# A change to a kernel

A Trainium2 kernel in raw Bass. Each change is traced through the code before it is run; then its result is given, and at the end why.

## The inputs

From the reference program:

~~~python
kernel_name = 'mk_macaron_d2_jaxref_r8_782ae7'
~~~

The reference program's inputs, by name, type and shape:

~~~text
L0_attn_hidden_states: float32 [1, 1024, 256]
L0_attn_Wq: float32 [256, 256]
L0_attn_Wk: float32 [256, 256]
L0_attn_Wv: float32 [256, 256]
L0_attn_Wo: float32 [256, 256]
L0_attn_learnable_bias: float32 [32, 128]
L0_attn_softmax_offset: float32 [32]
L0_ffn_gate_cp: float32 [2033]
L0_ffn_up_cp: float32 [2033]
L0_ffn_down_cp: float32 [2033]
L1_attn_w_q: float32 [256, 2048]
L1_attn_w_kv: float32 [256, 1024]
L1_attn_w_dense: float32 [2048, 256]
L1_ffn_w_gate_up: float32 [2048, 256]
L1_ffn_w_proj: float32 [256, 1024]
~~~

## The kernel

This version passes the check below. Parts that the changes do not touch are left out, as marked.

~~~python
import struct
from contextlib import ExitStack
import numpy as np
import concourse.bass as bass
from concourse import mybir
F32 = mybir.dt.float32
F32R = mybir.dt.float32r
BF16 = mybir.dt.bfloat16
F16 = mybir.dt.float16
U8 = mybir.dt.uint8
U32 = mybir.dt.uint32
ALU = mybir.AluOpType
ACT = mybir.ActivationFunctionType
AX_X = mybir.AxisListType.X
P = 128
S = 1024
D = 256
TB = S // P
KT = D // P
HALF = 512
# ... lines 21 to 27 left out
H0 = 32
D0 = D // H0
BAND = 128
GH = 4
NG = H0 // GH
QK_ROWS = 72
ROWS = 96
STRIP_ROWS = 32
SEQ = 3 * BAND
STRIP = SEQ - STRIP_ROWS
H1 = 16
GR = 4
DH = 128
# ... lines 41 to 46 left out
SEG_ROWS = 32
def spline_grid():
    t = np.linspace(0.0, NCTRL - 1.0, NW, dtype=np.float64)
    i = np.clip(np.floor(t).astype(np.int64), 0, NCTRL - 2)
    first = i[::P]
# ... lines 52 to 58 left out
def shape_constants():
    first, f0, in_next = spline_grid()
# ... lines 61 to 76 left out
    hi = round12(basis)
    lo = round12(basis - hi)
# ... lines 79 to 82 left out
    half = D0 // 2
# ... lines 84 to 93 left out
def control_rows():
    first, _, _ = spline_grid()
    row = np.arange(SEG_ROWS)
# ... lines 97 to 100 left out
def build(nc, a):
    ctx = ExitStack()
    with ctx:
        def sem(name):
            return ctx.enter_context(nc.semaphore(name))
# ... lines 106 to 115 left out
        with ExitStack() as named:
            bank = [named.enter_context(nc.psum_tensor(f"bank{i}", [P, HALF], F32))[:, :] for i in range(8)]
        pair = [ctx.enter_context(nc.psum_tensor(f"pair{i}", [P, 2 * HALF], F32)) for i in range(4)]
        keep = Zone(16512)
        X = keep("X", [P, TB, D], F32)
# ... lines 121 to 127 left out
        flipb = keep("flipb", [ROWS, STRIP_ROWS], BF16)
# ... lines 129 to 145 left out
        assert za.at <= zone_z
# ... lines 147 to 163 left out
        assert z.at <= 229344, z.at
# ... lines 165 to 169 left out
        gcR = z("gcR", [ROWS, 3, NCHUNK], F32R)
        assert z.at <= zone_f
        z = Zone(zone_q)
        btab = z("btab", [ROWS, 2 * P], F32)
        btabR = z("btabR", [ROWS, 2 * P], F32R)
        mask_in = z("mask_in", [P, NCHUNK // 4], U32)
# ... lines 176 to 186 stand in the diff
        zone_kt = z.at
        KT3 = z("KT3", [P, 3, GH, S], BF16)
        QT0 = z("QT0", [P, GH, S], BF16)
        zone_v = z.at
        V32 = z("V32", [P, 2, TB, GH, 32], F32)
        WOA = z("WOA", [P, 2, KT, D], F32R)
        MX = z("MX", [P, NG, TB, GH, 3], F32)
        assert z.at <= zone_f
        V9 = z("V9", [P, TB, H0, D0], F32)
        stripS = z("stripS", [P, GH, HALF], F32)
        stripT = z("stripT", [ROWS, 2, GH, STRIP], BF16)
# ... lines 198 to 202 left out
        offb = z("offb", [P, H0], F32)
# ... lines 204 to 214 left out
        assert z.at <= 229344, z.at
        q_keep = Zone(zone_w)("q_keep", [P, 6, QN], BF16)
        q_dram = nc.dram_tensor("q_dram", (6, P, QN), BF16, kind="Internal").ap()
# ... lines 218 to 227 left out
        WQK = z("WQK", [P, 2, KT, 2, D], F32R)
        WV = z("WV", [P, 2, KT, D], F32R)
        assert z.at <= zone_kt + 6 * GH * S
        rope = Zone(zone_v)("rope", [P, 2, S], F32)
        qk_dram = nc.dram_tensor("qk_dram", (2, 3, D0, H0, S), BF16, kind="Internal").ap()
        def queries(g):
            return QT2[:, g % 3 - 1, :, :] if g % 3 else QT0[:, :, :]
# ... lines 235 to 245 left out
        assert z.at <= 229344, z.at
# ... lines 247 to 249 left out
        for name in ("cst_in ident_in cst pool_cst off_in sp_mask_dn sp_gc sp_gp sp_gh sp_g2 sp_gl sp_gt sp_bt sp_mask sp_a sp_b sp_pred sp_hi sp_lo ln_stats ln_aggr "
                     "ln_veps ln_rstd ln_xn ln_tr ln_hi ln_lo x_new gate up silu h hhi hlo down ot yt sq sqa rs rms_v "
                     "rms_r wa_in wa_hi wa_lo rope_in qk_mm v_mm rt1 rt2 p_hi p_r1 p_mid p_lo p_lo_d pads v9 vst m_tr m_ev s1 s1_max m_ops "
                     "eo s2 seq_in seq_ops seq_out s2_exp pv acc_ev otr on wo_mm den quant_in q_out q_in q_sums q_signs q_abs_ q_ops q_tr q_ev w1_hi "
                     "w1_lo k_mm k_hi k_lo qp qp_hi qp_lo sc sc_mx sc_nm sc_exp tp tp_hi tp_lo pv1 rec_ pn ct_hi ct_lo "
                     "dn dn_acc fin_tr out").split():
            s[name] = sem(name)
        w0_in = [sem(f"w0_in{i}") for i in range(3)]
        xh_in = [sem(f"xh_in{i}") for i in range(2)]
        strip_s = [sem(f"strip_s{i}") for i in range(GH)]
        qk_in = [sem(f"qk_in{i}") for i in range(3)]
        qk_out = [sem(f"qk_out{i}") for i in range(2)]
# ... lines 262 to 267 stand in the diff
        NORM_AFTER = [1, 3, 4, None]
        AT_SUMS, AT_BACK, AT_ADD, AT_STATS, AT_APPLY, AT_TURN = MT + 3, MT + 4, MT + 4, MT + 5, MT + 6, MT + 7
        QUANT_BANKS = [6, 7, 0, 1, 2, 3]
        QUANT_OPS = 8
# ... lines 272 to 274 left out
        PIECES = [(0, slice(0, NCHUNK // 2)), (1, slice(0, NCHUNK // 2)), (0, slice(NCHUNK // 2, NCHUNK)), (1, slice(NCHUNK // 2, NCHUNK)),
                  (2, slice(0, NCHUNK))]
        AHEAD = 4
        CHUNKS_AT = {0: [4, 5], 1: [6, 7], 2: [8], 3: [9], 4: [10], 5: [11]}
        def chunks_in(f, t):
            return CHUNKS_AT.get(t, []) if f == 0 else []
# ... lines 281 to 284 left out
        def chunk_before(j):
            return {4: 2, 5: 3, 6: 4, 7: 5, 8: 6, 9: 8, 10: 9, 11: 10}.get(j)
        def count_chunks(pieces):
            return max(CHUNKS.index(p) for p in pieces) + 1
        PASSES2 = ((0, 0), (0, 1))
        TILES1 = []
        for ib in range(TB):
            j0 = max(0, (ib + 1) * P - HALF)
            TILES1.append((ib, 0, j0, (ib + 1) * P - j0))
# ... lines 294 to 300 stand in the diff
            return at_look1[(g, h, N1 - 1)] + 1
        def tiles2(jb):
            return [(b, max(b * HALF, jb * P), (b + 1) * HALF - max(b * HALF, jb * P)) for b in range(2) if jb * P < (b + 1) * HALF]
        def score_tiles(jb):
            out = []
            for b, i0, ni in reversed(tiles2(jb)):
                out += [(b, i0, ni, (0, 1))] if 2 * ni <= HALF else [(b, i0, ni, (0,)), (b, i0, ni, (1,))]
# ... lines 308 to 331 stand in the diff
        RING += [("o", NG - 1, 0), ("o", NG - 1, 1)]
# ... lines 333 to 342 stand in the diff
                elif kind == "m":
                    eng.wait_ge(s["m_ev"], 2 * n + h + 1)
                else:
                    eng.wait_ge(s["on"], 2 * n + h + 1)
        M_OPS = 6
        UNITS = ((1, 0), (0, 0), (1, 1), (0, 1))
        def unit_pair(u):
            return pair[(2, 3, 0, 1)[u]]
        STEPS = H1 * TB
        RT = []
        ORDER = [7, 0, 6, 1, 5, 2, 4, 3]
        def block_of(n):
            return ORDER[n % TB]
        KV = [(kind, 2 * j + half if kind == "k" else 4 * half + j) for half in range(2) for kind in "kv" for j in range(4)]
        Q_FIRST = 14
        def kv_bank(t):
            return bank[(4 if t < 8 else 0) + t % 4]
        def kv_part(t, part):
            kind, i = KV[t]
            return KH1[:, part, i // 2, HALF * (i % 2):HALF * (i % 2 + 1)] if kind == "k" else VH1[:, part, i, :]
# ... lines 363 to 387 left out
        def count_rt(use):
            return sum(1 for u in RT[:at_rt[use] + 1] if u[0] == use[0])
        def rt_bank(use):
            return bank[(4, 5, 3)[at_rt[use] % 3]]
        def wait_rt_bank(eng, use):
            i = at_rt[use] - 3
            if i >= 0:
                eng.wait_ge(s[{"t": "tp_lo", "q": "qp_lo", "d": "dn_acc"}[RT[i][0]]], count_rt(RT[i]))
        block = ctx.enter_context(nc.Block())
        @block.sync
        def _(sp):
# ... lines 399 to 405 left out
            sp.dma_start(mask_in[:, :], a["c_mask_in"]).then_inc(s["sp_mask"], 16)
            sp.dma_start(cprow[:, 2, :], a["cp"][2]).then_inc(w0_in[2], 16)
            sp.dma_start(X[:, 4:8, :], xv[:, 4:8, :]).then_inc(xh_in[1], 16)
            sp.dma_start(mask_dn[:, :], a["c_mask_dn"]).then_inc(s["sp_mask_dn"], 16)
# ... lines 410 to 437 stand in the diff
                sp.dma_start(dst, parts[:, u, q, :, :]).then_inc(qk_out[half], 16)
            def load_heads(g, cols, done):
                heads = slice(GH * g, GH * (g + 1))
                to_q = queries(g)
                for r in range(3):
                    src = qk_dram[1, :, :, heads, cols].rearrange("a j h t -> (a j) h t")
                    sp.dma_start(KT3[24 * r:24 * (r + 1), g % 3, :, cols], src).then_inc(done, 16)
                    n = D0 * (3 - r)
                    src = qk_dram[0, r:3, :, heads, cols].rearrange("a j h t -> (a j) h t")
                    sp.dma_start(to_q[24 * r:24 * r + n, :, cols], src).then_inc(done, 16)
                    if r:
                        src = qk_dram[0, 0:r, :, heads, cols].rearrange("a j h t -> (a j) h t")
                        sp.dma_start(to_q[24 * r + n:24 * (r + 1), :, cols], src).then_inc(done, 16)
            def load_group(g):
# ... lines 452 to 457 left out
                load_heads(g, slice(0, S), qk_in[g % 3])
            def quant_load(c):
                if c < 4:
                    src = a["w_gu"][4 * P * c:4 * P * (c + 1), :].rearrange("(b p) d -> p b d", p=P)
                    sp.dma_start(q_raw[:, :].rearrange("p (b d) -> p b d", b=4), src).then_inc(s["quant_in"], 16)
# ... lines 463 to 469 left out
                if g == 7:
                    sp.wait_ge(s["q_out"], 16 * 6)
                    sp.dma_start(q_keep[:, :, :], q_dram.rearrange("c p n -> p c n")).then_inc(s["q_in"], 16)
            def maxima_rows(g, half):
# ... lines 474 to 482 stand in the diff
                    for u in (2 * half, 2 * half + 1):
                        sp.wait_ge(s[done], u + 1)
                        write_part(u, q)
                for u, done, n in (((0, "p_lo_d", 1), (1, "p_lo_d", 2)), ((2, "p_lo", 1), (3, "p_lo_d", 3)))[half]:
                    sp.wait_ge(s[done], n)
                    write_part(u, 2)
# ... lines 489 to 499 stand in the diff
                    load_group(g + 2)
                if g + 1 < NG:
                    strips_second(g + 1)
                quant_turns(g)
                for half in range(2):
                    for h in range(2 * half, 2 * half + 2):
                        if g + 2 < NG:
                            strip_first(GH * (g + 2) + h)
# ... lines 508 to 510 left out
                    if g + 1 < NG:
                        maxima_rows(g + 1, half)
            sp.wait_ge(s["x_new"], 2 * TB)
            for c in range(5):
                if c >= 2:
                    sp.wait_ge(s["w1_lo"], c - 1)
                src = [a["w_dense"][0:8 * P, :].rearrange("(e p) n -> p e n", p=P), a["w_dense"][8 * P:16 * P, :].rearrange("(e p) n -> p e n", p=P),
# ... lines 518 to 521 left out
                elif c < 2:
                    dst = dst.rearrange("p (e n) -> p e n", e=8)
                sp.dma_start(dst, src).then_inc(raw_in[c % 2], 16)
# ... lines 525 to 530 left out
        def _(pool):
# ... lines 532 to 636 left out
            for m in range(STEPS):
                pool.wait_ge(s["rec_"], m + 1)
                rows = P1[:, m % 3, 0:P * (block_of(m) + 1)]
# ... lines 640 to 643 left out
        def _(act):
            def copy(out, in_):
                return act.activation(out, in_, ACT.Copy)
            def chunk_high(j):
                m, c = CHUNKS[j]
                act.wait_ge(s["sp_pred"], j + 1)
                copy(W0[:, m, 0, HALF * c:HALF * (c + 1)], bank[chunk_banks(j)[0]]).then_inc(s["sp_hi"], 1)
# ... lines 651 to 657 left out
            def coefficients_third(i):
                m, cols = PIECES[i]
                copy(gcR[2 * SEG_ROWS:ROWS, m, cols], cprow[:, m, cols]).then_inc(s["sp_g2"], 1)
            def transposed(i, halves=(0, 1)):
                for b in range(2 * halves[0], 2 * halves[-1] + 2):
                    act.wait_ge(s["ln_tr"], 4 * i + b + 1)
                    copy(lnH[:, b % 2, HALF * (b // 2):HALF * (b // 2 + 1)], bank[b]).then_inc(s["ln_hi"], 1)
            def finish(f, tc):
                act.wait_ge(s["down"], 2 * MT * f + MT * (tc + 1))
                for hh in range(2):
                    copy(OT[:, hh, HALF * tc:HALF * (tc + 1)], bank[2 * tc + hh]).then_inc(s["ot"], 1)
            def ffn(f, side=None):
                base, g = 2 * MT * f, f - 2
                n = NORM_AFTER[f]
                for t in range(2 * MT + 1):
                    if t < 2 * MT:
# ... lines 674 to 676 left out
                        act.activation(sil[:, t % 2, :], bank[4 + t % 2], ACT.Silu).then_inc(s["silu"], 1)
# ... lines 678 to 697 left out
            def attention_weights(i):
                if i == 0:
                    act.wait_ge(s["wa_in"], 16)
                src = wa_raw[:, :, D * i:D * (i + 1)]
                if i < 2:
                    src = src.rearrange("p k (h j) -> p k j h", h=H0)
                    dst = WQK[:, 0, :, i, :].rearrange("p k (j h) -> p k j h", h=H0)
                    act.activation(dst, src, ACT.Copy, scale=(D0 ** -0.5, 1.0)[i]).then_inc(s["wa_hi"], 1)
                else:
                    copy((WV, WOA)[i - 2][:, 0, :, :], src).then_inc(s["wa_hi"], 1)
            def qkv():
                act.wait_ge(s["seq_out"], 16)
                for half in range(2):
                    if half == 0:
                        transposed(TR_OF_SUB[1], (1,))
                    for u in (2 * half, 2 * half + 1):
                        act.wait_ge(s["rt2"], 2 * u + 2)
                        copy(parts[:, u, 0, :, :], rt[:, u, :, :]).then_inc(s["p_hi"], 1)
                    for u in (2 * half, 2 * half + 1):
                        act.wait_ge(s["p_r1"], u + 1)
                        copy(parts[:, u, 1, :, :], rt[:, u, :, :]).then_inc(s["p_mid"], 1)
                for i in range(TB // 2):
                    act.wait_ge(s["v_mm"], i + 1)
                    copy(V9[:, 2 * i:2 * i + 2, :, :].rearrange("p t h d -> p (t h d)"), bank[4 + i]).then_inc(s["v9"], 1)
            def maxima(g, half):
                act.wait_ge(s["m_tr"], 2 * g + half + 1)
                if g:
                    act.wait_ge(m_in[half], 32 * g)
                copy(MT3[:, half, :], ring_bank(("m", g, half)).bitcast(BF16)[0:3 * GH // 2, :]).then_inc(s["m_ev"], 1)
                act.wait_ge(s["m_ops"], M_OPS * (2 * g + half + 1))
                if g >= 2:
                    act.wait_ge(s["den"], 4 * (g - 2) + 3)
                heads = slice(2 * half, 2 * half + 2)
                act.activation(EO[:, g % 2, :, heads], mt[2][:, :, heads], ACT.Exp).then_inc(s["eo"], 1)
            def attention():
                for half in range(2):
                    maxima(0, half)
                for g in range(NG):
                    for st in range(2 * TB):
                        jb, h0 = st // 2, 2 * (st % 2)
                        for k, (b, i0, ni, hs) in enumerate(score_tiles(jb)):
                            i2 = at_s2(g, jb, h0, k)
# ... lines 740 to 743 left out
                            src = bank[2 + i2 % 3][:, 0:len(hs) * ni].rearrange("p (h n) -> p h n", h=len(hs))
                            act.activation(PT[:, jb % 2, h0 + hs[0]:h0 + hs[-1] + 1, o:o + ni], src, ACT.Exp).then_inc(s["s2_exp"], 1)
                        if st == 0 and g:
                            outputs(g - 1)
                        use = turn(g, st)
                        if use and use[0] == "m":
                            maxima(use[1], use[2])
                        if st == ABS_STEP and g < 6:
# ... lines 752 to 755 left out
            def outputs(g):
# ... lines 757 to 759 left out
                for b in range(2):
                    copy(oS[:, HALF * b:HALF * (b + 1)], bank[6 + b]).then_inc(s["acc_ev"], 1)
# ... lines 762 to 768 left out
            def quant_out(c):
                act.wait_ge(s["q_tr"], c + 1)
                src = bank[QUANT_BANKS[c]].bitcast(BF16)
                if c < 4:
                    copy(WGU1[:, :, 4 * P * c:4 * P * (c + 1)], src.rearrange("p (k n) -> p k n", k=2)).then_inc(s["q_ev"], 1)
                else:
                    copy(WD1[:, :, P * (c - 4):P * (c - 3)], src.rearrange("p (k n) -> p k n", k=8)).then_inc(s["q_ev"], 1)
# ... lines 776 to 781 left out
            def grouped():
# ... lines 783 to 792 left out
                def scores(n):
                    ib = block_of(n)
# ... lines 795 to 859 left out
        def _(pe):
            def products(out, lhs, rhs, passes, last_kt=KT, first=True, last=True):
                todo = [(k, l, r) for k in range(last_kt) for l, r in passes]
                for i, (k, l, r) in enumerate(todo):
                    ins = pe.matmul(out, lhs(l, k), rhs(r, k), start=first and i == 0, stop=last and i == len(todo) - 1)
# ... lines 865 to 885 left out
            def transposed(th):
                for hh in range(2):
                    for b in range(4):
                        ins = pe.transpose(bank[2 * th + hh][:, P * b:P * (b + 1)], xn[:, 4 * th + b, P * hh:P * (hh + 1)], ident)
# ... lines 890 to 896 left out
            def row_sums(f, tc):
# ... lines 898 to 900 left out
                for tb in range(4 * tc, 4 * tc + 4):
                    ins = pe.matmul(bank[2 * tc][:, tb:tb + 1], sqa[:, P * tb:P * (tb + 1)], ones[:, 0:1], start=True, stop=True)
                ins.then_inc(s["rs"], 1)
            def back(f, tc):
# ... lines 905 to 907 left out
                for b in range(2):
                    for q in range(2):
                        for hh in range(2):
                            tb = 2 * b + q
                            ins = pe.transpose(bank[2 * tc + b][:, D * q + P * hh:D * q + P * (hh + 1)],
                                               OT[:, hh, HALF * tc + P * tb:HALF * tc + P * (tb + 1)], ident)
                    ins.then_inc(s["yt"], 1)
            def ffn(f, side=None):
# ... lines 916 to 918 left out
                def gate_up(t):
# ... lines 920 to 924 left out
                    for m, (b, name, freed) in enumerate(((4, "gate", "silu"), (6, "up", "h"))):
# ... lines 926 to 933 left out
                        products(bank[b + t % 2], lhs, lambda p, k: ln(p, k, HALF * tc, HALF), passes).then_inc(s[name], 1)
                def down(t):
# ... lines 936 to 940 left out
                    for hh in range(2):
                        for i, (l, p) in enumerate(passes):
                            w = W0[:, 2, l, D * k + P * hh:D * k + P * (hh + 1)] if f < 2 else WD1[:, k, P * hh:P * (hh + 1)]
                            ins = pe.matmul(bank[2 * tc + hh], w, (hH if p == 0 else hL)[:, r, :],
                                            start=(k == 0 and i == 0), stop=(k == MT - 1 and i == len(passes) - 1))
                    ins.then_inc(s["down"], 1)
# ... lines 947 to 961 left out
            def qkv():
# ... lines 963 to 969 left out
                def project_v(half):
                    pe.wait_ge(s["rt1"], 3 * (half + 1))
                    for tb in range(4 * half, 4 * half + 4):
                        ins = products(bank[4 + tb // 2][:, D * (tb % 2):D * (tb % 2 + 1)], lambda p, k: ln(p, k, P * tb, P),
                                       lambda p, k: WV[:, p, k, :], PASSES3)
                        if tb % 2:
                            ins.then_inc(s["v_mm"], 1)
# ... lines 977 to 986 left out
                    project(u, 1).then_inc(s["qk_mm"], 1)
                project_v(1)
            def look1(i):
# ... lines 990 to 1002 stand in the diff
                if jb == 0 and k == 0:
# ... lines 1004 to 1009 stand in the diff
                if band_of(i0, ni, jb)[0] <= 0:
                    ins.then_inc(s["s2"], 1)
            def look2_band(g, jb, h0, k):
                if jb == 0 and h0 == 0:
                    pe.wait_ge(strip_t[g % 2], 48 * (g // 2 + 1))
                b, i0, ni, hs = score_tiles(jb)[k]
                n, at = band_of(i0, ni, jb)
                if n > 0:
                    for j, h in enumerate(hs):
                        for q in range(4):
                            rows = slice(STRIP_ROWS * q, STRIP_ROWS * (q + 1))
                            first = STRIP_ROWS * (3 - q) + at
                            ins = pe.matmul(bank[2 + at_s2(g, jb, h0, k) % 3][rows, ni * j:ni * j + n], flipb[:, :],
                                            stripT[:, g % 2, h0 + h, first:first + n], start=False, stop=True, skip_group_check=True)
                    ins.then_inc(s["s2"], 1)
            def values(g, jb, half):
                b, i0, ni = [t for t in tiles2(jb) if t[0] == half][0]
                pe.wait_ge(s["s2_exp"], N2 * g + first2[jb + 1])
                if jb == 0:
# ... lines 1029 to 1034 stand in the diff
                                    PT[:, jb % 2, h, o:o + ni], start=(jb == 0), stop=True, skip_group_check=True)
                if half == 1:
                    ins.then_inc(s["pv"], 1)
            def values_at(g, st):
                jb = st // 2 - 1
# ... lines 1040 to 1042 left out
                if g >= 0 and (len(halves) == 2 or st % 2 == 0):
                    values(g, jb, halves[st % 2])
            def outputs(g, w):
                use = ("o", g, w)
                pe.wait_ge(s["acc_ev"], 2 * g + w + 1)
                wait_ring(pe, use)
                for b in range(4):
                    ins = pe.transpose(ring_bank(use)[:, P * b:P * (b + 1)], oS[:, HALF * w + P * b:HALF * w + P * (b + 1)], ident)
                ins.then_inc(s["otr"], 1)
# ... lines 1052 to 1058 stand in the diff
                    ins = pe.transpose(to[0:3 * GH // 2, P * tb:P * (tb + 1)], src, identb[:, :])
                ins.then_inc(s["m_tr"], 1)
            def transposition(use):
# ... lines 1062 to 1072 stand in the diff
                        ahead = look1_at(g, st)
                        n = len(score_tiles(jb))
                        for k in range(n):
                            look2(g, jb, h, k)
# ... lines 1077 to 1083 left out
                        values_at(g, st)
                        for i in ahead[max(1, n - 1):]:
                            look1(i)
                        transposition(turn(g, st))
                values(NG - 1, TB - 1, 1)
                for w in range(2):
                    outputs(NG - 1, w)
            def attention_out():
                pe.wait_ge(s["on"], 2 * NG)
# ... lines 1093 to 1096 left out
                for tb in range(TB):
                    if tb == 4:
                        pe.wait_ge(s["q_ev"], 2)
                    ins = products(bank[4 + tb // 2][:, D * (tb % 2):D * (tb % 2 + 1)], lambda p, k: ln(p, k, P * tb, P),
                                   lambda p, k: WOA[:, p, k, :], PASSES3)
                    if tb % 2:
                        ins.then_inc(s["wo_mm"], 1)
            def quant_turn(first, last):
                if first == 0:
                    pe.wait_ge(s["q_in"], 16)
                    pe.wait_ge(s["acc_ev"], 2 * NG)
                for c in range(first, last):
                    dst = bank[QUANT_BANKS[c]].bitcast(BF16)
                    for b in range(8):
                        src = q_keep[:, c, D * (b % 4) + P * (b // 4):D * (b % 4) + P * (b // 4 + 1)] if c < 4 else q_keep[:, c, P * b:P * (b + 1)]
                        ins = pe.transpose(dst[:, P * b:P * (b + 1)], src, identb[:, :])
                    ins.then_inc(s["q_tr"], 1)
# ... lines 1114 to 1123 left out
            def grouped():
                pe.wait_ge(s["w1_lo"], 5)
                for t in range(16):
                    kind, i = KV[t]
# ... lines 1128 to 1145 left out
                    if kind == "k":
                        ins = products(to, lambda p, k: WKV1[:, p, k, DH * (i // 2):DH * (i // 2 + 1)], lambda p, k: ln(p, k, HALF * (i % 2), HALF), PASSES3)
                    else:
                        ins = products(to, lambda p, k: ln(p, k, P * i, P), lambda p, k: WKV1[:, p, k, GR * DH:2 * GR * DH], PASSES3)
                    ins.then_inc(s["k_mm"], 1)
                pe.wait_ge(s["k_lo"], 16)
                def scores(n):
                    h, ib = n // TB, block_of(n)
# ... lines 1154 to 1158 left out
                    for c in range(1 if ib < 4 else 2):
                        nj = min(HALF, P * (ib + 1) - HALF * c)
                        out = to[:, HALF * c:HALF * c + nj]
                        for i, (l, r) in enumerate(PASSES3):
                            ins = pe.matmul(out, QH1[:, h % 2, l, P * ib:P * (ib + 1)], KH1[:, r, h // (H1 // GR), HALF * c:HALF * c + nj],
                                            start=(i == 0), stop=(i == 2))
                    ins = pe.matmul(to[:, P * ib:P * (ib + 1)], identb[:, :], causalb[:, :], start=False, stop=True, skip_group_check=True)
# ... lines 1166 to 1173 left out
                for n in range(-1, LAST):
# ... lines 1175 to 1181 left out
                    if 0 <= n - T_LAG < STEPS:
                        m = n - T_LAG
                        pe.wait_ge(s["pn"], m + 1)
                        for c in tiles_t(m):
                            use = ("t", m, c)
                            wait_rt_bank(pe, use)
                            for b in range(min(4, block_of(m) + 1 - 4 * c)):
                                ins = pe.transpose(rt_bank(use)[:, P * b:P * (b + 1)], P1[:, m % 3, HALF * c + P * b:HALF * c + P * (b + 1)], ident)
                            ins.then_inc(s["tp"], 1)
                    if 0 <= n - PV_LAG < STEPS:
# ... lines 1192 to 1198 left out
                        for jb in range(nb):
                            for i, (l, r) in enumerate(PASSES3):
                                ins = pe.matmul(to, VH1[:, l, jb, DH * grp:DH * (grp + 1)], PT1[:, m % 3, r, P * jb:P * (jb + 1)],
# ... lines 1202 to 1204 left out
                for b in range(4):
                    for q in range(2):
                        for hh in range(2):
                            tb = 2 * b + q
                            ins = pe.transpose(bank[b][:, D * q + P * hh:D * q + P * (hh + 1)], ACC1[:, hh, P * ORDER.index(tb):P * (ORDER.index(tb) + 1)], ident)
# ... lines 1210 to 1232 left out
        def _(dve):
# ... lines 1234 to 1314 left out
            def ffn(f, side=None):
                base, g = 2 * MT * f, f - 2
                n = NORM_AFTER[f]
                for t in range(2 * MT + 1):
# ... lines 1319 to 1329 left out
                    if t >= 1:
                        u = base + t - 1
                        dve.wait_ge(s["hhi"], u + 1)
                        dve.tensor_tensor(hL[:, u % NHR, :], hf[:, u % 2, :], hH[:, u % NHR, :].bitcast(F32), ALU.subtract).then_inc(s["hlo"], 1)
# ... lines 1334 to 1347 left out
            def attention_weights(i):
                dve.wait_ge(s["wa_hi"], i + 1)
                src = wa_raw[:, :, D * i:D * (i + 1)]
                if i < 2:
                    src = src.rearrange("p k (h j) -> p k j h", h=H0)
                    hi, lo = (WQK[:, p, :, i, :].rearrange("p k (j h) -> p k j h", h=H0) for p in range(2))
                else:
                    hi, lo = ((WV, WOA)[i - 2][:, p, :, :] for p in range(2))
                for k in range(KT):
                    dve.scalar_tensor_tensor(out=lo[:, k], in0=src[:, k], scalar=D0 ** -0.5 if i == 0 else 1.0, in1=hi[:, k].bitcast(F32),
                                             op0=ALU.mult, op1=ALU.subtract).then_inc(s["wa_lo"], 1)
            def qkv():
                dve.wait_ge(s["rope_in"], 16)
                def rotate(u):
# ... lines 1362 to 1365 left out
                    dve.tensor_tensor(rt[:, u, :, :], ab, rope[:, 0, cols].unsqueeze(1).broadcast_to([P, 2, HALF]), ALU.mult).then_inc(s["rt1"], 1)
                    if u:
                        dve.wait_ge(s["rt2"], 2 * u)
                    for b in range(2):
                        dve.tensor_tensor(rs[:, b, :], ab[:, 1 - b, :], rope[:, 1, cols], ALU.mult).then_inc(s["rt1"], 1)
                    dve.wait_ge(s["rt1"], 3 * u + 3)
                    for b in range(2):
                        dve.tensor_tensor(rt[:, u, b, :], rt[:, u, b, :], rs[:, b, :], (ALU.subtract, ALU.add)[b]).then_inc(s["rt2"], 1)
                def rest(u):
                    dve.wait_ge(s["p_hi"], u + 1)
                    dve.tensor_tensor(rt[:, u, :, :], rt[:, u, :, :], parts[:, u, 0, :, :], ALU.subtract).then_inc(s["p_r1"], 1)
                def low(u):
                    dve.wait_ge(s["p_mid"], u + 1)
                    dve.tensor_tensor(parts[:, u, 2, :, :], rt[:, u, :, :], parts[:, u, 1, :, :], ALU.subtract).then_inc(s["p_lo_d"], 1)
# ... lines 1380 to 1394 left out
                dve.wait_ge(s["pool_cst"], 12)
            def maximum(i):
                g, h, k = LOOK1[i]
                ib, slot, j0, nj = TILES1[k]
# ... lines 1399 to 1405 stand in the diff
                else:
# ... lines 1407 to 1412 stand in the diff
                heads = slice(2 * half, 2 * half + 2)
                top, rest, eo = (t[:, :, heads] for t in mt)
                dve.wait_ge(s["s1_max"], head_done(g, 2 * half + 1))
                if n:
                    dve.wait_ge(s["m_ops"], b)
                dve.tensor_reduce(top, MX[:, g, :, heads, :], AX_X, ALU.max, negate=True).then_inc(s["m_ops"], 1)
                dve.wait_ge(s["m_ops"], b + 1)
                if g:
                    dve.wait_ge(s["m_tr"], n - 1)
                    dve.wait_ge(s["eo"], n - 1)
                dve.tensor_copy(M3[:, :, heads, 0], top).then_inc(s["m_ops"], 1)
                dve.wait_ge(s["m_ops"], b + 2)
                dve.tensor_tensor(rest, top, M3[:, :, heads, 0], ALU.subtract).then_inc(s["m_ops"], 1)
                dve.wait_ge(s["m_ops"], b + 3)
                dve.tensor_copy(M3[:, :, heads, 1], rest).then_inc(s["m_ops"], 1)
                dve.wait_ge(s["m_ops"], b + 4)
                dve.tensor_tensor(M3[:, :, heads, 2], rest, M3[:, :, heads, 1], ALU.subtract).then_inc(s["m_ops"], 1)
                off = offb[:, GH * g + 2 * half:GH * g + 2 * half + 2].unsqueeze(1).broadcast_to([P, TB, 2])
                dve.tensor_tensor(eo, top, off, ALU.add).then_inc(s["m_ops"], 1)
            def outputs(g, w):
# ... lines 1433 to 1435 left out
                tok = slice(4 * w, 4 * (w + 1))
                o = ring_bank(("o", g, w)).rearrange("p (b h e) -> p b h e", b=4, h=GH)
                dve.tensor_tensor(DEN[:, tok, :], o[:, :, :, D0], EO[:, g % 2, tok, :], ALU.add).then_inc(s["den"], 1)
                dve.wait_ge(s["den"], 2 * i + 1)
                dve.reciprocal(REC[:, tok, :], DEN[:, tok, :]).then_inc(s["den"], 1)
                dve.wait_ge(s["den"], 2 * i + 2)
# ... lines 1442 to 1448 stand in the diff
                        for i in look1_at(g, st):
                            maximum(i)
                        use = turn(g, st)
                        if use and use[0] == "o":
                            outputs(use[1], use[2])
                        if st == 0 and 1 <= g < 7:
                            group_sums(g - 1)
                for w in range(2):
                    outputs(NG - 1, w)
            def attention_out():
                transposed(2)
                for tb in range(TB):
                    dve.wait_ge(s["wo_mm"], tb // 2 + 1)
                    dve.tensor_tensor(X[:, tb, :], bank[4 + tb // 2][:, D * (tb % 2):D * (tb % 2 + 1)], X[:, tb, :], ALU.add).then_inc(s["x_new"], 1)
            def group_sums(c):
# ... lines 1464 to 1466 left out
                dve.tensor_reduce(q_sum[:, :], q_abs[:, :].rearrange("p (g e) -> p g e", e=QG), AX_X, ALU.add).then_inc(s["q_sums"], 1)
            def layer1_weights(c):
                dve.wait_ge(s["w1_hi"], c + 1)
                dve.tensor_tensor(layer1_part(c, 1), w_raw[:, c % 2, :], layer1_part(c, 0).bitcast(F32), ALU.subtract).then_inc(s["w1_lo"], 1)
            def queries_low(h, c):
                dve.wait_ge(s["qp_hi"], 2 * h + c + 1)
                cols = slice(HALF * c, HALF * (c + 1))
                dve.tensor_tensor(QH1[:, h % 2, 1, cols], rt_bank(("q", h, c)), QH1[:, h % 2, 0, cols], ALU.subtract).then_inc(s["qp_lo"], 1)
            def grouped():
                for t in range(16):
# ... lines 1477 to 1489 left out
                    dve.tensor_tensor(kv_part(t, 1), kv_bank(t), kv_part(t, 0), ALU.subtract).then_inc(s["k_lo"], 1)
                def scores(n):
                    ib = block_of(n)
# ... lines 1493 to 1495 left out
                    dve.tensor_reduce(mx1[:, n % 2:n % 2 + 1], pair[n % 2][:, 0:P * (ib + 1)], AX_X, ALU.max).then_inc(s["sc_mx"], 1)
# ... lines 1497 to 1500 left out
                def accumulate(b, c):
# ... lines 1502 to 1504 left out
                    src = rt_bank(use)
                    if b == 0:
                        dve.tensor_copy(acc, src).then_inc(s["dn_acc"], 1)
                    else:
                        dve.wait_ge(s["dn_acc"], 4 * (b - 1) + c + 1)
                        dve.tensor_tensor(acc, src, acc, ALU.add).then_inc(s["dn_acc"], 1)
                for n in range(-1, LAST):
# ... lines 1512 to 1519 left out
                    if 0 <= n - EV_LAG < STEPS:
                        m = n - EV_LAG
                        for c in tiles_t(m):
# ... lines 1523 to 1525 left out
                            cols = slice(HALF * c, HALF * c + P * nb)
                            dve.tensor_tensor(PT1[:, m % 3, 1, cols], rt_bank(use)[:, 0:P * nb], PT1[:, m % 3, 0, cols], ALU.subtract).then_inc(s["tp_lo"], 1)
# ... lines 1528 to 1530 left out
                    if 0 <= n - CT_LAG < STEPS and (n - CT_LAG) % 4 == 3:
                        q = (n - CT_LAG) // 4
                        dve.wait_ge(s["ct_hi"], q + 1)
                        cols = slice(HALF * (q % 2), HALF * (q % 2 + 1))
                        ct = CT1[q // 2 % 2]
                        dve.tensor_tensor(ct[:, 1, cols], bank[6 + q % 2], ct[:, 0, cols].bitcast(F32), ALU.subtract).then_inc(s["ct_lo"], 1)
                    for b, c in dense_at(n):
                        accumulate(b, c)
                for tb in range(TB):
# ... lines 1540 to 1554 stand in the diff
            products(1)
            spline_basis()
            for i in range(2):
                coefficients(i)
# ... lines 1559 to 1597 left out
def kernel(**inputs):
# ... lines 1599 to 1601 left out
    rows = control_rows()
# ... lines 1603 to 1625 left out
~~~

## The check

Each version is built for the chip and then run in the instruction-level simulator with its race detector on. The run must end, and the outputs must be finite and agree with the reference within bounds. A version can fail by a data race, a semaphore race, a deadlock, NaN or inf, wrong values, a read of memory that it has not written, or a refusal by the build. The simulator fills memory that was never written with NaN and refuses most reads of bytes that still belong to an earlier tile.

## Change 1, to the kernel above

~~~diff
--- before.py
+++ after.py
@@ -176,11 +176,12 @@
         mask_dn = z("mask_dn", [P, NCHUNK // 4], U32)
         assert z.at <= 229344
         flip = z("flip", [ROWS, STRIP_ROWS], F32)
-        seq = z("seq", [H0, SEQ], F32)
-        seq_r = z("seq_r", [H0, SEQ], F32)
-        seqb = z("seqb", [H0, 3, SEQ], BF16)
+        NSEQ, LSEQ = H0 + GH, SEQ - 1
+        seq = z("seq", [NSEQ, SEQ], F32)
+        seq_r = z("seq_r", [NSEQ, SEQ], F32)
+        seqb = z("seqb", [NSEQ, 3, SEQ], BF16)
         assert z.at <= 229344
-        seq_dram = nc.dram_tensor("seq_dram", (3, H0, SEQ), BF16, kind="Internal").ap()
+        seq_dram = nc.dram_tensor("seq_dram", (3, NSEQ, SEQ), BF16, kind="Internal").ap()
         z = Zone(zone_z)
         MT3 = z("MT3", [3 * GH // 2, 2, S], BF16)
         oS = z("oS", [P, S], F32)
@@ -262,6 +263,7 @@
         qk_first = sem("qk_first")
         m_in = [sem(f"m_in{i}") for i in range(2)]
         strip_t = [sem(f"strip_t{i}") for i in range(2)]
+        strip_f = sem("strip_f")
         raw_in = [sem(f"raw_in{i}") for i in range(2)]
         TR_OF_SUB = [0, 1, 3, 4, 5, 6]
         SUB_OF_FFN = [0, 2, 3, 5]
@@ -294,7 +296,8 @@
             for c, j in enumerate(range(0, j0, HALF)):
                 TILES1.append((ib, c + 1, j, min(HALF, j0 - j)))
         N1 = len(TILES1)
-        LOOK1 = [(0, h, k) for lo, hi in ((0, 4), (4, N1)) for h in range(GH) for k in range(lo, hi)]
+        PAIRS = [(h, k) for lo, hi in ((0, 4), (4, N1)) for h in range(0, GH, 2) for k in range(lo, hi)]
+        LOOK1 = [(0, h + i, k) for h, k in PAIRS for i in range(2)]
         LOOK1 += [(g, h, k) for g in range(1, NG) for h in range(GH) for k in range(N1)]
         at_look1 = {t: i for i, t in enumerate(LOOK1)}
         def head_done(g, h):
@@ -308,24 +311,25 @@
             return out
         first2 = [sum(2 * len(score_tiles(j)) for j in range(jb)) for jb in range(TB + 1)]
         N2 = first2[TB]
-        LEAD = 12
-        PER_STEP = [2, 2, 3, 3, 3, 3, 3, 3, 3, 3, 3, 3, 3, 3, 4, 4]
-        assert sum(PER_STEP) == GH * N1
-        FIRST_TURNS = {head_done(0, 1) + 2: ("m", 0, 0), head_done(0, 3) + 3: ("m", 0, 1)}
+        LEAD, LEAD_FIRST = 12, 4
+        PER_STEP = [[4, 4, 4, 4, 4, 4, 4, 4, 3, 3, 3, 3, 3, 3, 3, 3]]
+        PER_STEP += [[2, 2, 3, 3, 3, 3, 3, 3, 3, 3, 3, 3, 3, 3, 4, 4]] * (NG - 1)
+        assert sum(PER_STEP[0]) == GH * N1 + LEAD - LEAD_FIRST and sum(PER_STEP[1]) == GH * N1
+        FIRST_TURNS = {PAIRS.index((0, N1 - 1)) + 2: 0}
         TURNS = {2: ("o", -1, 0), 3: ("o", -1, 1), 7: ("m", 1, 0), 13: ("m", 1, 1)}
         def turn(g, st):
             kind, d, h = TURNS.get(st, (None, -NG, 0))
             return (kind, g + d, h) if 0 <= g + d < NG else None
         def look1_at(g, st):
-            first = GH * N1 * (g + 1) + LEAD + sum(PER_STEP[:st])
-            return [i for i in range(first, first + PER_STEP[st]) if i < len(LOOK1)]
+            first = (GH * N1 * (g + 1) + LEAD if g else GH * N1 + LEAD_FIRST) + sum(PER_STEP[g][:st])
+            return [i for i in range(first, first + PER_STEP[g][st]) if i < len(LOOK1)]
         def band_of(i0, ni, jb):
             return min(2 * P - (i0 - jb * P), ni), i0 - jb * P
         def at_s2(g, jb, h0, k):
             return N2 * g + first2[jb] + len(score_tiles(jb)) * (h0 // 2) + k
         RING = []
-        for i in range(GH * N1 + LEAD):
-            RING += [("s", i, 0)] + ([FIRST_TURNS[i]] if i in FIRST_TURNS else [])
+        for i in range(GH * N1, GH * N1 + LEAD_FIRST):
+            RING += [("s", i, 0)]
         for g in range(NG):
             for st in range(2 * TB):
                 RING += [("s", i, 0) for i in look1_at(g, st)] + ([turn(g, st)] if turn(g, st) else [])
@@ -333,10 +337,14 @@
         at_ring = {u: i for i, u in enumerate(RING)}
         RING_BANKS = (0, 1, 5)
         def ring_bank(use):
+            if use[0:2] == ("m", 0):
+                return bank[6 + use[2]]
             return bank[RING_BANKS[at_ring[use] % 3]]
         def wait_ring(eng, use):
             i = at_ring[use] - 3
-            if i >= 0:
+            if i < 0:
+                eng.wait_ge(s["s1_max"], GH * N1)
+            else:
                 kind, n, h = RING[i]
                 if kind == "s":
                     eng.wait_ge(s["s1_max"], n + 1)
@@ -410,28 +418,33 @@
             sp.dma_start(causal[:, :], a["c_causal"]).then_inc(s["cst_in"], 16)
             bc = a["band_cols"]
             sp.dma_start(flip[:, :], a["c_flip"]).then_inc(s["seq_in"], 16)
-            sp.dma_start(seq[:, 0:2 * P], bc[:, P - 1, :]).then_inc(s["seq_in"], 16)
-            sp.dma_start(seq[:, 2 * P:SEQ], bc[:, 0, P:2 * P]).then_inc(s["seq_in"], 16)
+            for rows, src in ((slice(0, H0), bc), (slice(H0, NSEQ), a["band_rows"][0:GH])):
+                sp.dma_start(seq[rows, 0:2 * P], src[:, P - 1, :]).then_inc(s["seq_in"], 16)
+                sp.dma_start(seq[rows, 2 * P:LSEQ], src[:, 0, P + 1:2 * P]).then_inc(s["seq_in"], 16)
             sp.wait_ge(s["sp_lo"], 12)
             sp.dma_start(wa_raw[:, :, :], a["wqkvo"].rearrange("(k p) n -> p k n", p=P)).then_inc(s["wa_in"], 16)
             sp.dma_start(rope[:, :, :].rearrange("p w t -> p (w t)"), a["c_rope"]).then_inc(s["rope_in"], 16)
             sp.wait_ge(s["seq_ops"], 6)
-            sp.dma_start(seq_dram.rearrange("q h t -> h q t"), seqb[:, :, :]).then_inc(s["seq_out"], 16)
+            sp.dma_start(seq_dram[:, :, 0:LSEQ].rearrange("q h t -> h q t"), seqb[:, :, 0:LSEQ]).then_inc(s["seq_out"], 16)
             sp.wait_ge(s["x_new"], TB)
             off = a["off"]
             sp.dma_start(offb[:, :], bass.AP(off.tensor, off.offset, [[0, P], [1, H0]])).then_inc(s["off_in"], 16)
             def strip_first(v):
-                if v >= GH:
+                if v >= 2 * GH:
                     sp.wait_ge(s["s1_max"], head_done(v // GH - 1, v % GH))
                 sp.dma_start(stripS[:, v % GH, HALF - 2 * P:HALF], a["band_rows"][v]).then_inc(strip_s[v % GH], 16)
             def strips_second(g):
                 if g == 0:
                     sp.wait_ge(s["seq_out"], 16)
+                if g == 1:
+                    sp.wait_ge(s["s1_max"], GH * N1)
                 if g >= 2:
                     sp.wait_ge(s["s2"], N2 * (g - 1))
+                strips(GH * g, g % 2, strip_t[g % 2])
+            def strips(row, buf, done):
                 for q in range(3):
-                    src = bass.AP(seq_dram.tensor, seq_dram.offset + SEQ * (H0 * q + GH * g), [[1, STRIP_ROWS], [SEQ, GH], [1, STRIP]])
-                    sp.dma_start(stripT[STRIP_ROWS * q:STRIP_ROWS * (q + 1), g % 2, :, :], src).then_inc(strip_t[g % 2], 16)
+                    src = bass.AP(seq_dram.tensor, seq_dram.offset + SEQ * (NSEQ * q + row), [[1, STRIP_ROWS], [SEQ, GH], [1, STRIP]])
+                    sp.dma_start(stripT[STRIP_ROWS * q:STRIP_ROWS * (q + 1), buf, :, :], src).then_inc(done, 16)
             def write_part(u, q):
                 side, half = UNITS[u]
                 dst = qk_dram[side, q, :, :, HALF * half:HALF * (half + 1)].rearrange("(b d) h t -> (d h) b t", b=2)
@@ -474,9 +487,10 @@
                 sp.wait_ge(s["m_ev"], 2 * g + half + 1)
                 for i in range(2):
                     sp.dma_start(queries(g)[ROWS:ROWS + 3, 2 * half + i, :], MT3[3 * i:3 * i + 3, half, :]).then_inc(m_in[half], 16)
+            strips_second(0)
+            strips(H0, 1, strip_f)
             for h in range(GH):
-                strip_first(h)
-            strips_second(0)
+                strip_first(GH + h)
             sp.wait_ge(s["pads"], 2)
             for half in range(2):
                 for q, done in enumerate(("p_hi", "p_mid")):
@@ -489,11 +503,7 @@
                 sp.wait_ge(qk_out[half], 16 * 6)
                 load_heads(0, slice(HALF * half, HALF * (half + 1)), (qk_first, qk_in[0])[half])
             load_group(1)
-            for h in range(2):
-                strip_first(GH + h)
             maxima_rows(0, 0)
-            for h in range(2, GH):
-                strip_first(GH + h)
             maxima_rows(0, 1)
             for g in range(NG):
                 if g + 2 < NG:
@@ -990,13 +1000,38 @@
                 g, h, k = LOOK1[i]
                 ib, _, j0, nj = TILES1[k]
                 use = ("s", i, 0)
-                if i == 0:
-                    pe.wait_ge(qk_first, 16 * 8)
-                elif i == 4 * GH or (g and h == 0 and k == 0):
+                if h == 0 and k == 0:
                     pe.wait_ge(qk_in[g % 3], 16 * 8 * (g // 3 + 1))
                 wait_ring(pe, use)
                 pe.matmul(ring_bank(use)[:, 0:nj], queries(g)[0:ROWS, h, P * ib:P * (ib + 1)], KT3[0:ROWS, g % 3, h, j0:j0 + nj],
                           start=True, stop=True).then_inc(s["s1"], 1)
+            def look1_pair(n):
+                h0, k = PAIRS[n]
+                ib, slot, j0, nj = TILES1[k]
+                if n == 0:
+                    pe.wait_ge(qk_first, 16 * 8)
+                    pe.wait_ge(s["rt1"], 9)
+                elif n == 1:
+                    pe.wait_ge(s["rt1"], 12)
+                elif n == 2:
+                    pe.wait_ge(s["v9"], TB // 4)
+                elif n >= 3:
+                    pe.wait_ge(s["s1_max"], 2 * (n - 2))
+                if n == 2 * 4:
+                    pe.wait_ge(qk_in[0], 16 * 8)
+                for i in range(2):
+                    ins = pe.matmul(bank[2 * (n % 3) + i][:, 0:nj], queries(0)[0:ROWS, h0 + i, P * ib:P * (ib + 1)], KT3[0:ROWS, 0, h0 + i, j0:j0 + nj],
+                                    start=True, stop=True, skip_group_check=True)
+                if slot == 0:
+                    if n == 0:
+                        pe.wait_ge(strip_f, 48)
+                    w = min(2 * P, nj)
+                    for i in range(2):
+                        for q in range(4):
+                            first = STRIP_ROWS * (3 - q) + 2 * P - w
+                            ins = pe.matmul(bank[2 * (n % 3) + i][STRIP_ROWS * q:STRIP_ROWS * (q + 1), nj - w:nj], flipb[:, :],
+                                            stripT[:, 1, h0 + i, first:first + w], start=False, stop=True, skip_group_check=True)
+                ins.then_inc(s["s1"], 2)
             def look2(g, jb, h0, k):
                 b, i0, ni, hs = score_tiles(jb)[k]
                 i2 = at_s2(g, jb, h0, k)
@@ -1004,6 +1039,8 @@
                     pe.wait_ge(m_in[h0 // 2], 32 * (g + 1))
                 if i2 >= 3:
                     pe.wait_ge(s["s2_exp"], i2 - 2)
+                else:
+                    pe.wait_ge(s["s1_max"], GH * N1)
                 for j, h in enumerate(hs):
                     ins = pe.matmul(bank[2 + i2 % 3][:, ni * j:ni * (j + 1)], KT3[:, g % 3, h0 + h, P * jb:P * (jb + 1)],
                                     queries(g)[:, h0 + h, i0:i0 + ni], start=(j == 0), stop=True, skip_group_check=True)
@@ -1029,6 +1066,8 @@
                     pe.wait_ge(s["vst"], g + 1)
                     if g:
                         pe.wait_ge(s["acc_ev"], 2 * g)
+                    else:
+                        pe.wait_ge(s["m_ev"], 2)
                 for h in range(GH):
                     o = i0 - jb * P
                     ins = pe.matmul(bank[6 + b][32 * h:32 * (h + 1), i0 - HALF * b:i0 - HALF * b + ni], V32[:, g % 2, jb, h, :],
@@ -1052,7 +1091,10 @@
             def maxima(g, half):
                 use = ("m", g, half)
                 pe.wait_ge(s["m_ops"], M_OPS * (2 * g + half) + M_OPS - 1)
-                wait_ring(pe, use)
+                if g:
+                    wait_ring(pe, use)
+                else:
+                    pe.wait_ge(s["v9"], TB // 2)
                 to = ring_bank(use).bitcast(BF16)
                 for tb in range(TB):
                     src = M3[:, tb, 2 * half:2 * half + 2, :].rearrange("p h q -> p (h q)")
@@ -1062,11 +1104,13 @@
                 if use:
                     (outputs if use[0] == "o" else maxima)(use[1], use[2])
             def attention():
-                pe.wait_ge(s["v9"], TB // 2)
-                pe.wait_ge(s["rt1"], 12)
-                for i in range(GH * N1 + LEAD):
+                for n in range(len(PAIRS)):
+                    look1_pair(n)
+                    if n in FIRST_TURNS:
+                        maxima(0, FIRST_TURNS[n])
+                for i in range(GH * N1, GH * N1 + LEAD_FIRST):
                     look1(i)
-                    transposition(FIRST_TURNS.get(i))
+                maxima(0, 1)
                 for g in range(NG):
                     for st in range(2 * TB):
                         jb, h = st // 2, 2 * (st % 2)
@@ -1399,7 +1443,7 @@
                 out = ring_bank(("s", i, 0))[:, 0:nj]
                 mx = MX[:, g, ib, h, slot:slot + 1]
                 if k == 0:
-                    dve.wait_ge(strip_s[h], 16 * (g + 1))
+                    dve.wait_ge(strip_s[h], 16 * g)
                 dve.wait_ge(s["s1"], i + 1)
                 if slot == 0:
                     dve.tensor_tensor_reduce(out, out, stripS[:, h, HALF - nj:HALF], 1.0, LOWEST, ALU.add, ALU.max, mx).then_inc(s["s1_max"], 1)
@@ -1407,6 +1451,14 @@
                     dve.tensor_reduce(mx, out, AX_X, ALU.max).then_inc(s["s1_max"], 1)
                 if k == N1 - 1 and h % 2:
                     maxima(g, h // 2)
+            def maximum_pair(n):
+                h0, k = PAIRS[n]
+                ib, slot, j0, nj = TILES1[k]
+                dve.wait_ge(s["s1"], 2 * n + 2)
+                src = pair[n % 3][:, :].rearrange("p (h j) -> p h j", h=2)[:, :, 0:nj]
+                dve.tensor_reduce(MX[:, 0, ib, h0:h0 + 2, slot], src, AX_X, ALU.max).then_inc(s["s1_max"], 2)
+                if k == N1 - 1:
+                    maxima(0, h0 // 2)
             def maxima(g, half):
                 n = 2 * g + half
                 b = M_OPS * n
@@ -1442,7 +1494,9 @@
                 dst = xn[:, tok, GH * D0 * g:GH * D0 * (g + 1)].rearrange("p b (h e) -> p b h e", h=GH)
                 dve.tensor_tensor(dst, o[:, :, :, 0:D0], REC[:, tok, :].unsqueeze(3).broadcast_to([P, 4, GH, D0]), ALU.mult).then_inc(s["on"], 1)
             def attention():
-                for i in range(GH * N1 + LEAD):
+                for n in range(len(PAIRS)):
+                    maximum_pair(n)
+                for i in range(GH * N1, GH * N1 + LEAD_FIRST):
                     maximum(i)
                 for g in range(NG):
                     for st in range(2 * TB):
@@ -1540,15 +1594,15 @@
                     dve.wait_ge(s["fin_tr"], tb // 2 + 1)
                     dve.tensor_tensor(X[:, tb, :], bank[tb // 2][:, D * (tb % 2):D * (tb % 2 + 1)], X[:, tb, :], ALU.add).then_inc(s["x_new"], 1)
             def sequences():
-                dve.wait_ge(s["seq_in"], 48)
+                dve.wait_ge(s["seq_in"], 80)
                 dve.tensor_copy(flipb[:, :], flip[:, :]).then_inc(s["seq_ops"], 1)
-                dve.tensor_copy(seqb[:, 0, :], seq[:, :]).then_inc(s["seq_ops"], 1)
+                dve.tensor_copy(seqb[:, 0, 0:LSEQ], seq[:, 0:LSEQ]).then_inc(s["seq_ops"], 1)
                 dve.wait_ge(s["seq_ops"], 2)
-                dve.tensor_tensor(seq_r[:, :], seq[:, :], seqb[:, 0, :], ALU.subtract).then_inc(s["seq_ops"], 1)
+                dve.tensor_tensor(seq_r[:, 0:LSEQ], seq[:, 0:LSEQ], seqb[:, 0, 0:LSEQ], ALU.subtract).then_inc(s["seq_ops"], 1)
                 dve.wait_ge(s["seq_ops"], 3)
-                dve.tensor_copy(seqb[:, 1, :], seq_r[:, :]).then_inc(s["seq_ops"], 1)
+                dve.tensor_copy(seqb[:, 1, 0:LSEQ], seq_r[:, 0:LSEQ]).then_inc(s["seq_ops"], 1)
                 dve.wait_ge(s["seq_ops"], 4)
-                dve.tensor_tensor(seqb[:, 2, :], seq_r[:, :], seqb[:, 1, :], ALU.subtract).then_inc(s["seq_ops"], 2)
+                dve.tensor_tensor(seqb[:, 2, 0:LSEQ], seq_r[:, 0:LSEQ], seqb[:, 1, 0:LSEQ], ALU.subtract).then_inc(s["seq_ops"], 2)
             norm_stats(0, 0)
             products(0)
             norm_apply(0, 0)
~~~

### Trace

1. Hunks in order.
 - `seq`, `seq_r`, `seqb` and `seq_dram` grow from 32 to 36 rows, and 383 columns are used.
 - `strip_f` is a new semaphore.
 - `PAIRS` reorders `LOOK1` for group 0.
 - `LEAD_FIRST`, `PER_STEP`, `FIRST_TURNS` and `RING` are rebuilt.
 - `ring_bank` sends ("m", 0, half) to banks 6 and 7. `wait_ring` gains an early wait.
 - SP loads four more sequence rows, writes `stripT` buffer 1 early, and starts `stripS` at group 1.
 - PE gets `look1_pair` (banks 0 to 5, `strip_f`, `s1` by 2). `look2`, `values` and `maxima` get waits.
 - DVE gets `maximum_pair` (`pair[n % 3]`, `s1_max` by 2). `strip_s` waits drop to `16 * g`, and `sequences` waits for 80.

2. Sequence bytes. `seq[rows, 0:2 * P]` fills 0 to 255 and `seq[rows, 2 * P:LSEQ]` fills 256 to 382 with 127 elements, matching `P + 1:2 * P`. Are unwritten bytes read? `strips` reads element r + x with r ≤ 31 and x ≤ 351, so at most 382. Column 383 is neither computed nor stored nor read. `seq_in` gets flip plus four DMAs: 5 × 16 = 80. This closes at `seq_dram[:, :, 0:LSEQ]`.

3. Does the content match the old `stripS` add? Row p of a band depends on c − p. Sequence index m holds c − p = m − 127: row 127 gives m = c, and row 0 gives m = 256 at c = 129, which is `P + 1`. The matmul places seq[127 − (32q + p) + 2P − w + x] at column nj − w + x, so c = 2P − w + x, right-aligned as `stripS[:, h, HALF - nj:HALF]` was. For nj = 128, w = 128 and c starts at 128. For nj = 512, w = 256 and `first` + w is at most 96 + 256 = 352 = `STRIP`. For `band_cols` the old start was column `P`, the new one `P + 1`; the two agree only where the bias has saturated, and the new one is the exact diagonal. Three bf16 parts keep about fp32 precision. The fill value of masked entries in `band_rows` is in left-out lines; one that is finite, also once rounded to bf16, is needed, as it already is for any mask in `band_cols`.

4. Who orders `flipb` and `stripT[:, 1]` before PE reads them? DVE writes `flipb` first in `seq_ops`. SP waits `seq_ops` 6, stores, waits `seq_out` 16 in `strips_second(0)`, then `strips(H0, 1, strip_f)` issues three DMAs. PE waits `strip_f` 48, the full total. Full counts mean landed data by the Trainium skill's DMA page. Overwriting by `strips_second(1)` waits `s1_max` 48, after every pair was reduced. It raises `strip_t[1]` to 48, as `look2_band` for g = 1 expects, because `strip_f` is separate. Whether another buffer shares buffer 1's bytes during qkv lies in left-out layout lines.

5. PSUM for the pairs. There are 12 tiles (ib 0 to 3 one each, 4 to 7 two each), so 24 pairs.
 - n = 0 uses banks 0 and 1, last read by `rotate(2)` through `unit_pair`; `rt1` ≥ 9 covers it.
 - n = 1 uses banks 2 and 3, covered by 12.
 - n = 2 uses banks 4 and 5, evacuated by `v9` 1 and 2, covered by `TB // 4` = 2.
 - n = 3 waits 2 × 1 = 2, the reduce of pair 0. n = 23 waits 42, the reduce of pair 20. Both are exact.
 
 The band matmuls use `start=False` after a 128-row `start=True` in the same bank, so the bits are set in all four quadrants and they add. The second head has its own bank, so no clear reaches the first. `s1` fires on the last matmul; the tensor engine page says matmuls complete in program order.

6. Inputs of the pairs. n = 0 to 7 use k 0 to 3, with queries and keys below 512, covered by `qk_first` 128 (2 + 3 + 3 DMAs). n = 8 is k = 4, behind `qk_in[0]` 128.

7. `maximum_pair` legality. The source is [P, 2, nj] over two banks of one pair, and the output `MX[:, 0, ib, h0:h0 + 2, slot]` is [P, 2] in SBUF. One PSUM input is allowed, and reading several banks in one instruction is allowed. `s1` ≥ 2n + 2 matches. `maxima(0, 0)` comes after n = 15 with `s1_max` = 32 = `head_done(0, 1)`; `maxima(0, 1)` after n = 23 with 48. Both close.

8. Turns and banks 6 and 7. `FIRST_TURNS` is {17: 0}. PE after pair 17 waits `m_ops` 5, which DVE reaches after pair 15 without PE's help. It also waits `v9` 4, so banks 6 and 7 are evacuated. ACT's `ring_bank(("m", 0, half))` picks the same bank. Does `values` write over it too soon? For g = 0, jb = 0, `pe.wait_ge(s["m_ev"], 2)` orders it after both copies.

9. Handover to the ring. `RING` begins with ("s", 48..51). look1(48), (49) and (50) use banks 0, 1 and 5 and wait 48 on `s1_max`; look1(51) uses bank 0 and waits 49. DVE waits `s1` 49 upward, and the totals agree: 24 × 2 + 1. `look2` with i2 < 3 uses banks 2, 3 and 4 after 48. PE's `maxima(0, 1)` waits 11, reached before DVE's `maximum(48)`. No cycle appears.

10. `PER_STEP[0]` sums to 32 + 24 = 56, and 52 + 56 = 108 = 96 + 12, where g = 1 starts. Turn 7 needs 24 tiles of group 1 and 36 are issued; turn 13 needs 48 and 54 are issued. For jb = 0 there are four score tiles, and `ahead[max(1, n - 1):]` leaves one at the end; the interleaved part is left out but was already written for variable lengths.

11. `stripS`. Group 1 loads first into each slot, making `strip_s[h]` 16 = `16 * g`. v = 8 waits `head_done(1, 0)`, then the count is 32 for g = 2. No reader of group 0 remains, since `maximum_pair` does not touch `stripS`. On SP, `maxima_rows(0, 1)` needs `m_ev` 2, which follows all pairs, so the `strips_second(1)` wait is already met there.

12. M3 reuse: DVE `maxima(1, 0)` falls within step 4 and waits `m_tr` ≥ 1 and `eo` ≥ 1, both produced by the initial turn. Half 1 of group 0 writes other heads' columns. That holds.

13. Weighing: no fault is found in printed lines. The riskiest new access is the early `stripT` buffer 1 with its reuse, closed by `sp.wait_ge(s["s1_max"], GH * N1)`. The residue is the unseen mask value and the unseen layout. The forecast is a pass.

Verdict before the run: it passes the check (chance of passing: 82 in 100).

### Result

The version read memory that it had not written, or went out of bounds.

~~~text
RuntimeError: Attempt to read data for psum tensor pair0 (id: 9) accessed memory that's potentially conflicting with
  - bank0 (line 117, 
~~~

## Trying a fix

The message says that a read through `pair0` touches bytes that may still belong to `bank0`; it is cut after line 117, where `bank` is allocated. Those tensors share bytes with `pair`. In `look1_pair`, n = 0 writes `bank[2 * (n % 3) + i]`, thus banks 0 and 1, with the score matmuls and the band matmuls. `maximum_pair(0)` then waits `s1` 2 and reads `pair[n % 3]`, thus `pair0`. The order is right, but the name that wrote the bytes is not the name that reads them. The change's new reduction set this off. The repair must keep one tensor from write to read. Splitting the reduction by bank would undo the paired read, so both matmul outputs move to `pair`. Printed ring, `look2`, `values` and group 0 maxima turns write and read `bank` consistently.

~~~diff
--- before.py
+++ after.py
@@ -1021,5 +1021,5 @@
                     pe.wait_ge(qk_in[0], 16 * 8)
                 for i in range(2):
-                    ins = pe.matmul(bank[2 * (n % 3) + i][:, 0:nj], queries(0)[0:ROWS, h0 + i, P * ib:P * (ib + 1)], KT3[0:ROWS, 0, h0 + i, j0:j0 + nj],
+                    ins = pe.matmul(pair[n % 3][:, HALF * i:HALF * i + nj], queries(0)[0:ROWS, h0 + i, P * ib:P * (ib + 1)], KT3[0:ROWS, 0, h0 + i, j0:j0 + nj],
                                     start=True, stop=True, skip_group_check=True)
                 if slot == 0:
@@ -1030,5 +1030,5 @@
                         for q in range(4):
                             first = STRIP_ROWS * (3 - q) + 2 * P - w
-                            ins = pe.matmul(bank[2 * (n % 3) + i][STRIP_ROWS * q:STRIP_ROWS * (q + 1), nj - w:nj], flipb[:, :],
+                            ins = pe.matmul(pair[n % 3][STRIP_ROWS * q:STRIP_ROWS * (q + 1), HALF * i + nj - w:HALF * i + nj], flipb[:, :],
                                             stripT[:, 1, h0 + i, first:first + w], start=False, stop=True, skip_group_check=True)
                 ins.then_inc(s["s1"], 2)
~~~

Both heads' scores and bands now go through `pair[n % 3]` at columns `HALF * i` onward, exactly the columns that `maximum_pair` reads. Physical banks, the one-bank limit and every semaphore count stay as they were. The later ring and `look2` tiles overwrite their bytes through `bank` before reading them. What remains is a fault that the early stop hid: the mask value in the band rows, or the unprinted layout around buffer 1 of `stripT`. A pass is likelier than not. Chance of passing: 80 in 100.

The patched version passed the check.

The run confirms that with both matmuls writing `pair[n % 3]` the refusal is gone and no other failure shows; the patched version was not run on a chip. Banks, columns, waits and arithmetic are unchanged, so the patch quiets the check while the program does the same as before. It gives up no overlap and no part of the change. Reducing each head through its own `bank` name is another place, at the cost of the paired read.

## Why change 1 failed

The rule comes from the stated check, a refusal of bytes that still belong to an earlier tile, and from the message. The `bank` list is allocated inside `with ExitStack() as named:`, which closes before `pair` is allocated, so the two are separate PSUM tensors over the same bytes. Before the change, `ring_bank(("s", i, 0))` named the tile for both the matmul and the reduction. By the Trainium skill's PSUM page, `has_written` bits belong to physical PSUM and tensors aliasing a bank share them. The chip sees addresses, not names, so only the checker objects (chip not run).

The trace in hindsight. Step 7 went wrong. It took "The source is [P, 2, nj] over two banks of one pair" and checked operand shape, PSUM input count and the `s1` count, but not under which tensor name those bytes had been written. Step 5 worked with bank numbers, treating `bank[0]` and the first half of `pair[0]` as one thing. That holds for addresses, but not for the check's record of owners.

Step 13 therefore named the wrong riskiest access; the early `stripT` reuse is not what failed, and the patched version passes with it. Step 3 takes each band entry to depend on c − p alone, which no printed line shows; the passing run agrees with it, and the index arithmetic recounts correctly. The semaphore and ring counts in steps 5, 6, 9 and 10 also recount.

To carry over. When a change makes an instruction read bytes through another tensor than before, as when two PSUM banks are read as one wider view, check that the latest write of those bytes went through the tensor that is read. Matching addresses and a correct semaphore do not satisfy a checker that tracks ownership by tensor.
